# A change to a kernel

A Trainium2 kernel in raw Bass. Each change is traced through the code before it is run; then its result is given, and at the end why.

## The inputs

From the reference program:

~~~python
kernel_name = 'mk_cond_seq_d2_seqx_r4_b43e31'
~~~

The reference program's inputs, by name, type and shape:

~~~text
x: float32 [32, 256, 256]
cond_1024: float32 [32, 256]
L0_cond_w_norm1: float32 [256]
L0_cond_t1_w1: float32 [256, 256]
L0_cond_t1_b1: float32 [256]
L0_cond_t1_w2: float32 [256, 512]
L0_cond_t1_b2: float32 [512]
L0_cond_w_norm2: float32 [256]
L0_cond_t2_w1: float32 [256, 256]
L0_cond_t2_b1: float32 [256]
L0_cond_t2_w2: float32 [256, 512]
L0_cond_t2_b2: float32 [512]
L0_cond_wq: float32 [256, 256]
L0_cond_bq: float32 [256]
L0_cond_wk: float32 [256, 256]
L0_cond_bk: float32 [256]
L0_cond_wv: float32 [256, 256]
L0_cond_bv: float32 [256]
L0_cond_wo: float32 [256, 256]
L0_cond_bo: float32 [256]
L0_cond_w_gate: float32 [256, 1024]
L0_cond_w_up: float32 [256, 1024]
L0_cond_w_down: float32 [1024, 256]
L1_cond_ln_g: float32 [256]
L1_cond_ln_b: float32 [256]
L1_cond_Wg: float32 [256, 256]
L1_cond_bg: float32 [256]
L1_cond_Wb: float32 [256, 256]
L1_cond_bb: float32 [256]
L1_cond_Wqkv: float32 [768, 256]
L1_cond_bqkv: float32 [768]
L1_cond_Wp: float32 [256, 256]
L1_cond_bp: float32 [256]
L1_cond_W1: float32 [1024, 256]
L1_cond_b1: float32 [1024]
L1_cond_W2: float32 [256, 1024]
L1_cond_b2: float32 [256]
~~~

## The kernel

This version passes the check below. Parts that the changes do not touch are left out, as marked.

~~~python
from contextlib import ExitStack
import numpy as np
import concourse.bass as bass
from concourse import mybir
ALU = mybir.AluOpType
ACT = mybir.ActivationFunctionType
AX_X = mybir.AxisListType.X
F32 = mybir.dt.float32
F32R = mybir.dt.float32r
P = 128
B = 32
S = 256
D = 256
H = 16
HD = D // H
FF = 1024
KT = D // P
TT = S // P
FT = FF // P
PAIRS = FT // 2
# ... lines 21 to 23 left out
WCOLS = KT * 1024
EPS = 1e-5
RING = 3
FIRST_LOOPED, LAST_LOOPED = 3, 30
# ... lines 28 to 50 left out
class Events:
    def __init__(self, sem, layer):
# ... lines 53 to 55 left out
        self.gs_loaded = sem(f"gs_loaded{layer}")
        self.stack0 = sem(f"stack0{layer}")
        self.stack1 = sem(f"stack1{layer}")
        self.rows0 = sem(f"rows0{layer}")
        self.rows1 = sem(f"rows1{layer}")
        self.swapped = sem(f"swapped{layer}")
        self.s_made = sem(f"s_made{layer}")
        self.maxed = sem(f"maxed{layer}")
        self.t_made = sem(f"t_made{layer}")
        self.exped = sem(f"exped{layer}")
        self.pv_made = sem(f"pv_made{layer}")
        self.o_taken = sem(f"o_taken{layer}")
        self.o_turned = sem(f"o_turned{layer}")
        self.o_normed = sem(f"o_normed{layer}")
        self.a_turned = sem(f"a_turned{layer}")
        self.a_high = sem(f"a_high{layer}")
        self.a_low = sem(f"a_low{layer}")
        self.out_made = sem(f"out_made{layer}")
        self.res_added = sem(f"res_added{layer}")
        self.msA = sem(f"msA{layer}")
        self.rstdA = sem(f"rstdA{layer}")
        self.scaledA = sem(f"scaledA{layer}")
        self.turnedA = sem(f"turnedA{layer}")
        self.affineA = sem(f"affineA{layer}")
        self.highA = sem(f"highA{layer}")
        self.lowA = sem(f"lowA{layer}")
        self.msB = sem(f"msB{layer}")
        self.rstdB = sem(f"rstdB{layer}")
        self.scaledB = sem(f"scaledB{layer}")
        self.turnedB = sem(f"turnedB{layer}")
        self.affineB = sem(f"affineB{layer}")
        self.highB = sem(f"highB{layer}")
        self.lowB = sem(f"lowB{layer}")
        self.qk_made = sem(f"qk_made{layer}")
        self.qk_biased = sem(f"qk_biased{layer}")
        self.coss = sem(f"coss{layer}")
        self.sins = sem(f"sins{layer}")
        self.roped = sem(f"roped{layer}")
        self.qk_high = sem(f"qk_high{layer}")
        self.qk_low = sem(f"qk_low{layer}")
        self.v_made = sem(f"v_made{layer}")
        self.v_taken = sem(f"v_taken{layer}")
        self.m_turned = sem(f"m_turned{layer}")
        self.m_taken = sem(f"m_taken{layer}")
        self.gate_made = sem(f"gate_made{layer}")
        self.up_made = sem(f"up_made{layer}")
        self.gelued = sem(f"gelued{layer}")
        self.multed = sem(f"multed{layer}")
# ... lines 104 to 110 stand in the diff
        self.finished = sem(f"finished{layer}")
        self.link = sem(f"link{layer}")
def build_program(nc, x, w_all, w_small, vecs, condT, rows, tables, out):
    mid = nc.dram_tensor("mid", (B, S, D), F32, kind="Internal").ap()
    gs_rows = nc.dram_tensor("gs_rows", (B, 2 * D), F32, kind="Internal").ap()
    with ExitStack() as ctx:
        def sb(name, shape, dt=F32):
            return ctx.enter_context(nc.sbuf_tensor(name, shape, dt))
        def sem(name):
            return ctx.enter_context(nc.semaphore(name))
        wh = [sb(f"wh{c}", [P, WCOLS], F32R) for c in range(4)]
        wl = [sb(f"wl{c}", [P, WCOLS], F32R) for c in range(4)]
# ... lines 123 to 129 left out
        hid_h = sb("hid_h", [P, FT, S], F32R)
        hid_l = sb("hid_l", [P, FT, S], F32R)
        probs = sb("probs", [P, 2, TT, 4, S])
        val = sb("val", [P, RING, TT, H, HD + 1])
        rope = sb("rope", [P, 2, S])
        x_in = sb("x_in", [P, TT, D])
        x_res = sb("x_res", [P, TT, D])
        x_mid = sb("x_mid", [P, TT, D])
        x_ffn = sb("x_ffn", [P, TT, D])
        xn = sb("xn", [P, TT, D])
        nf = sb("nf", [P, KT, S])
        nah, nal = sb("nah", [P, KT, S], F32R), sb("nal", [P, KT, S], F32R)
        nbh, nbl = sb("nbh", [P, KT, S], F32R), sb("nbl", [P, KT, S], F32R)
        qk = sb("qk", [P, KT, 2, S])
        qk_sw = sb("qk_sw", [P, 2, S])
        qk_hl = sb("qk_hl", [P, KT, 4, S], F32R)
        gated = sb("gated", [P, 2, 2, S])
        oT = sb("oT", [P, 4, S])
# ... lines 148 to 154 left out
        attn = xn
        xnA = [x_in, qk_sw]
# ... lines 157 to 164 left out
        mxT = sb("mxT", [8, 2, S], F32R)
        st6 = [sb("st6a", [P, TT, 6]), sb("st6b", [P, TT, 6])]
        mv = [sb("mva", [P, TT, 2]), sb("mvb", [P, TT, 2])]
        ms = [sb("msa", [P, TT]), sb("msb", [P, TT])]
        rstd = [sb("rstda", [P, TT]), sb("rstdb", [P, TT])]
        mhalf = sb("mhalf", [P, TT])
        zero = sb("zero", [P, TT])
# ... lines 172 to 177 stand in the diff
        vectors_in = sem("vectors_in")
        staged = [sem(f"chunk{c}_in") for c in range(4)]
# ... lines 180 to 195 left out
        ev = [Events(sem, 0), Events(sem, 1)]
        def at(b):
            return slice(b, b + 1) if isinstance(b, int) else bass.ds(b, 1)
        def act_of(b):
            return not isinstance(b, int) or 0 <= b < B
        def wait(eng, s, b, per, c):
            if isinstance(b, int):
                if b >= B:
                    b, c = B - 1, per
# ... lines 205 to 207 left out
                eng.wait_ge(s, b + c)
            else:
# ... lines 210 to 227 stand in the diff
            uses = USES[L]
            u = [x[0] for x in uses].index(name)
            return d_bank[(m * len(uses) + u) % 3]
        def wait_dense(eng, L, i, name):
            uses = USES[L]
            n = len(uses)
            u = [x[0] for x in uses].index(name)
            for back in range(1, 2 * n):
                k = u - 3 * back
                it, slot = k // n, k % n
# ... lines 238 to 244 stand in the diff
                wait(eng, s, b, per, c)
                return
# ... lines 247 to 253 stand in the diff
                    step(r + j, (FIRST_LOOPED + j) % RING)
            for i in range(LAST_LOOPED, last_iteration(L) + 1):
                step(i, i % RING)
        block = ctx.enter_context(nc.Block())
# ... lines 258 to 269 stand in the diff
            pe.wait_ge(consts, 3)
            pe.wait_ge(vectors_in, 16 * 5)
            for net in range(2):
                for m in range(KT):
                    for k in range(KT):
                        last = mm(bank[0][:, (net * 2 + m) * B:(net * 2 + m + 1) * B],
# ... lines 276 to 306 left out
            for L in range(2):
                n = ev[L]
                ah, al = wh[0], wl[0]
# ... lines 310 to 348 left out
                def o_turn(i, m, b, tt):
                    o = dense(L, i, m, f"o{tt}")
                    wait(pe, n.o_taken, b, 4, 4)
                    wait_dense(pe, L, i, f"o{tt}")
                    for g in range(4):
                        last = turn(o[:, g * P:(g + 1) * P], oT[:, g, tt * P:(tt + 1) * P])
                    last.then_inc(n.o_turned, 1)
                def x_turn(i, m, b, name, src, ready, per, made):
                    o = dense(L, i, m, name)
                    wait(pe, ready, b, per, per)
                    wait_dense(pe, L, i, name)
                    for t in range(KT):
                        for tt in range(TT):
                            last = turn(o[:, t * S + tt * P:t * S + (tt + 1) * P], src[:, tt, t * P:(t + 1) * P])
                    last.then_inc(made, 1)
                def project_qk(i, m, b, t):
# ... lines 365 to 374 left out
                def project_v(i, m, b):
# ... lines 376 to 382 left out
                def project_out(i, m, b):
# ... lines 384 to 387 left out
                    for tt in range(TT):
# ... lines 389 to 391 left out
                        last = mm(o[:, tt * D:(tt + 1) * D], ones_r[:, :], obias[:, L, :], start=False, stop=True,
                                  skip_group_check=True)
                    last.then_inc(n.out_made, 1)
                def max_turn(i, m, b, half):
# ... lines 396 to 402 left out
                def ffn_in(i, m, b, name, w_h, w_l, p, made):
                    o = dense(L, i, m, name)
                    if name == "G0":
                        wait(pe, n.highB, b, 1, 1)
                        wait(pe, n.lowB, b, 1, 1)
                    wait_dense(pe, L, i, name)
                    for f in range(2):
                        c = (2 * p + f) * P
# ... lines 411 to 427 stand in the diff
                        if act_of(i):
                            scores(i, r_s, h)
                        if act_of(i - 1):
# ... lines 431 to 469 stand in the diff
            V = nc.vector
            links = [0]
# ... lines 472 to 534 left out
            for L in range(2):
# ... lines 536 to 550 left out
                def stats(b, which, src, made):
# ... lines 552 to 570 left out
                def scale_x(b, which, src, dst, ready, done):
# ... lines 572 to 579 left out
                def halves(b, hi, lo, ready, high, low, used):
                    wait(dve, ready, b, 2, 2)
                    used()
                    V.tensor_copy(hi[:, :, :], nf[:, :, :]).then_inc(high, 1)
                    wait(dve, high, b, 1, 1)
                    V.tensor_tensor(lo[:, :, :], nf[:, :, :], hi[:, :, :].bitcast(F32), ALU.subtract).then_inc(low, 1)
                def norm_o(i, m, b, tt):
# ... lines 587 to 598 left out
                def attn_low(i, m, b):
                    o = dense(L, i, m, "oT")
                    wait(dve, n.a_high, b, 1, 1)
                    wait(dve, n.out_made, b - 1, 1, 1)
                    V.tensor_tensor(atl[:, :, :], o[:, :].rearrange("p (t n) -> p t n", t=KT), ath[:, :, :].bitcast(F32),
                                    ALU.subtract).then_inc(n.a_low, 1)
                def add_res(i, m, b):
# ... lines 606 to 608 left out
                    if L == 0:
                        wait(dve, n.ffn_copied, b - 1, 1, 1)
                    else:
                        wait(dve, n.shifted, b - 1, 1, 1)
                    V.tensor_tensor(x_mid[:, :, :], o[:, :].rearrange("p (t n) -> p t n", t=TT), x_res[:, :, :],
                                    ALU.add).then_inc(n.res_added, 1)
                    wait(dve, n.res_added, b, 1, 1)
                def times_cos(b, t):
                    wait(dve, n.qk_biased, b, 4, 2 * t + 2)
                    wait(dve, n.swapped, b, 128, 64 * t + 64)
                    V.tensor_tensor(qk[:, t, :, :], qk[:, t, :, :], rope[:, 0:1, :].broadcast_to([P, 2, S]),
# ... lines 620 to 637 stand in the diff
                    wait(dve, n.up_made, b, 4, p + 1)
                    V.tensor_tensor(gated[:, p % 2, :, :], gated[:, p % 2, :, :], o[:, :].rearrange("p (t n) -> p t n", t=2),
                                    ALU.mult).then_inc(n.multed, 1)
                def hid_lower(b, p):
                    wait(dve, n.h_high, b, 4, p + 1)
                    V.tensor_tensor(hid_l[:, 2 * p:2 * p + 2, :], gated[:, p % 2, :, :], hid_h[:, 2 * p:2 * p + 2, :].bitcast(F32),
                                    ALU.subtract).then_inc(n.h_low, 1)
                def scale_row(b):
                    wait(dve, n.scaledB, b, 2, 2)
                    wait(dve, n.gs_loaded, b, 16, 16)
# ... lines 648 to 706 stand in the diff
            A = nc.scalar.activation
            act.wait_ge(vectors_in, 16 * 5)
# ... lines 709 to 719 left out
            for L in range(2):
# ... lines 721 to 733 left out
                def affine(i, m, b, name, which, made, done, free):
                    o = dense(L, i, m, name)
                    wait(act, made, b, 1, 1)
                    free()
                    for t in range(KT):
                        A(nf[:, t, :], o[:, t * S:(t + 1) * S], ACT.Identity, scale=mod[:, which, t, at(b)],
                          bias=mod[:, which + 1, t, at(b)]).then_inc(done, 1)
                def attn_high(i, m, b):
                    o = dense(L, i, m, "oT")
                    wait(act, n.a_turned, b, 1, 1)
                    wait(act, n.out_made, b - 1, 1, 1)
                    A(ath[:, :, :], o[:, :].rearrange("p (t n) -> p t n", t=KT), ACT.Copy).then_inc(n.a_high, 1)
# ... lines 746 to 756 stand in the diff
                          bias=vec[:, c:c + 1]).then_inc(n.qk_biased, 1)
                def qk_higher(b, t):
                    if L == 0:
                        wait(act, n.roped, b, 2, t + 1)
                    else:
                        wait(act, n.qk_biased, b, 4, 2 * t + 2)
                    wait(act, n.stack0 if t == 0 else n.stack1, b - 1, 96, 96)
                    A(qk_hl[:, t, 1:3, :], qk[:, t, :, :], ACT.Copy).then_inc(n.qk_high, 1)
                def take_m(i, m, b, half):
                    o = dense(L, i, m, "m" + "AB"[half])
                    wait(act, n.m_turned, b, 2, half + 1)
                    wait(act, n.rows0 if half == 0 else n.rows1, b - 1, 32, 32)
                    A(mxT[:, half, :], o[0:8, 0:S], ACT.Copy).then_inc(n.m_taken, 1)
                def take_v(i, m, b, r):
                    o = dense(L, i, m, "V")
                    wait(act, n.v_made, b, 1, 1)
                    wait(act, n.pv_made, b - RING, 4, 4)
                    A(val[:, r, :, :, 0:HD], o[:, :].rearrange("p (t h c) -> p t h c", t=TT, h=H),
                      ACT.Copy).then_inc(n.v_taken, 1)
                def gelu(i, m, b, p):
# ... lines 777 to 832 stand in the diff
            G = nc.gpsimd
            G.memset(ident[:, :], 0.0).then_inc(consts, 1)
            pool.wait_ge(consts, 2)
            G.affine_select(out=ident[:, :], in_=ident[:, :], compare_op=ALU.not_equal, fill=1.0, base=0,
                            pattern=[[-1, P]], channel_multiplier=1).then_inc(consts, 1)
            pool.wait_ge(presets, 2)
            for L in range(2):
                n = ev[L]
                def root(b, which, made, done, used, per):
                    wait(pool, made, b, 6, 6)
                    wait(pool, used, b - 1, per, per)
                    G.tensor_tensor(rstd[which][:, :], ms[which][:, :], mhalf[:, :], ALU.pow).then_inc(done, 1)
# ... lines 845 to 854 stand in the diff
                            wait(pool, n.gs_loaded, i - 2, 16, 16)
                            wait(pool, n.scaledB, i - 2, 2, 2)
                            wait(pool, n.stored, i - 3, 16, 16)
                            G.tensor_tensor(x_outs[1], x_mid[:, :, :], gs[:, 1:2, :].broadcast_to([P, TT, D]),
                                            ALU.add).then_inc(n.shifted, 1)
                            wait(pool, n.shifted, i - 2, 1, 1)
                            wait(pool, n.scaled_row, i - 2, 1, 1)
                            G.tensor_tensor(x_outs[1], x_outs[1], x_ffn[:, :, :], ALU.add).then_inc(n.finished, 1)
                    if L == 0:
# ... lines 864 to 869 stand in the diff
                            G.tensor_tensor(x_ffn[:, :, :], x_mid[:, :, :], zero[:, :].unsqueeze(2).broadcast_to([P, TT, D]),
                                            ALU.add).then_inc(n.ffn_copied, 1)
                run(pool, L, step)
        @block.sync
        def _(sp):
# ... lines 875 to 883 left out
            for L in range(2):
# ... lines 885 to 889 left out
                def load_x(b):
                    wait(sp, n.turnedA if L == 0 else n.scaledA, b - 1, 1 if L == 0 else 2, 1 if L == 0 else 2)
                    sp.dma_start(x_in[:, :, :], tokens(src, b)).then_inc(n.x_loaded, 16)
                def load_res(b):
                    wait(sp, n.res_added, b - 1, 1, 1)
                    sp.dma_start(x_res[:, :, :], tokens(src, b)).then_inc(n.res_loaded, 16)
                def load_gs(b):
                    wait(sp, n.finished, b - 1, 1, 1)
                    sp.dma_start(gs.rearrange("p a n -> p (a n)"),
# ... lines 899 to 906 stand in the diff
                    wait(sp, n.t_made, b - RING, H, H)
                    for par in range(2):
                        for piece, js in enumerate((slice(1, 3), slice(1, 4, 2), slice(0, 3, 2))):
                            p0 = 64 * par + HD * piece
                            sp.dma_start(stack[p0:p0 + HD, r, HALF * t:HALF * (t + 1), :, :].bitcast(F32),
                                         qk_hl[64 * par:64 * par + 64, t, js, :].bitcast(F32))\
                              .then_inc(n.stack0 if t == 0 else n.stack1, 16)
                def max_rows(b, r, half):
                    wait(sp, n.m_taken, b, 2, half + 1)
                    for par in range(2):
                        p0 = 64 * par + ROWS
                        sp.dma_start(stack[p0:p0 + 1, r, HALF * half:HALF * (half + 1), 0, :].bitcast(F32),
# ... lines 919 to 959 stand in the diff
                    for r in range(RING):
                        for par in range(2):
# ... lines 962 to 972 stand in the diff
def kernel(**inputs):
# ... lines 974 to 983 left out
    q1, k1, v1 = (qkv[:, :, j].reshape(D, D).T for j in range(3))
# ... lines 985 to 1021 left out
~~~

## The check

Each version is built for the chip and then run in the instruction-level simulator with its race detector on. The run must end, and the outputs must be finite and agree with the reference within bounds. A version can fail by a data race, a semaphore race, a deadlock, NaN or inf, wrong values, a read of memory that it has not written, or a refusal by the build. The simulator fills memory that was never written with NaN and refuses most reads of bytes that still belong to an earlier tile. The race detector takes semaphore waits and drains, with what follows from them, as order. Queue order serves between TensorE's matmuls and transposes, except in the row-tile case below; on another engine it does not order a compute instruction's write after an earlier compute instruction's read, whatever the distance. It also counts as data races, when nothing orders them, two engines on one PSUM bank and 32-partition quadrant, reads included; two matmuls from different row tiles of one tiling mode into one bank and quadrant; and two Pool instructions in which different Q7 cores both read or both write the same 16 partitions, the cores being counted from each operand's start partition. A wait on an engine's compute instruction covers its earlier compute instructions. Most reads of SBUF or PSUM bytes last written under another tensor's name are refused, padding included.

## Change 1, to the kernel above

~~~diff
--- before.py
+++ after.py
@@ -104,7 +104,8 @@
         self.h_high = sem(f"h_high{layer}")
         self.h_low = sem(f"h_low{layer}")
         self.down_made = sem(f"down_made{layer}")
-        self.ffn_added = sem(f"ffn_added{layer}")
+        self.ffn_added0 = sem(f"ffn_added0{layer}")
+        self.ffn_added1 = sem(f"ffn_added1{layer}")
         self.ffn_copied = sem(f"ffn_copied{layer}")
         self.shifted = sem(f"shifted{layer}")
         self.scaled_row = sem(f"scaled_row{layer}")
@@ -172,6 +173,7 @@
         turn_mark = sb("turn_mark", [P, 1])
         rc = sb("rc", [P, TT, H])
         x_outs = [x_ffn, gated[:, 1]]
+        swaps = [qk_sw[:, :, :], gated[:, 1]]
         gs = gated[:, 0]
         bank = [ctx.enter_context(nc.psum_tensor(f"bank{k}", [P, 512], F32)) for k in range(8)]
         s_bank, t_bank, o_bank, d_bank = bank[0:2], bank[2:4], bank[4], bank[5:8]
@@ -210,18 +212,19 @@
                 eng.wait_ge(s, b * per + c)
         def ring_uses(L):
             n = ev[L]
-            uses = [("o0", -2, n.o_normed, 2, 1), ("o1", -2, n.o_normed, 2, 2), ("TA", 1, n.affineA, 2, 2),
-                    ("oT", -2, n.a_low, 1, 1), ("q0", 1, n.qk_biased, 4, 2), ("out", -2, n.res_added, 1, 1),
-                    ("q1", 1, n.qk_biased, 4, 4)]
             if L == 0:
-                uses += [("TB", -2, n.affineB, 2, 2), ("dn", -3, n.ffn_added, 1, 1)]
-            uses += [("mA", 0, n.m_taken, 2, 1), ("V", 1, n.v_taken, 1, 1)]
-            if L == 0:
-                uses += [("G0", -2, n.gelued, 4, 1), ("U0", -2, n.multed, 4, 1)]
-            uses += [("mB", 0, n.m_taken, 2, 2)]
-            if L == 0:
-                for p in range(1, PAIRS):
-                    uses += [(f"G{p}", -2, n.gelued, 4, p + 1), (f"U{p}", -2, n.multed, 4, p + 1)]
+                uses = [("out", -2, n.res_added, 1, 1), ("d0", -3, n.ffn_added0, 1, 1), ("q0", 1, n.qk_biased, 4, 2),
+                        ("q1", 1, n.qk_biased, 4, 4), ("TB", -2, n.affineB, 2, 2), ("d1", -3, n.ffn_added1, 1, 1),
+                        ("mA", 0, n.m_taken, 2, 1), ("V", 1, n.v_taken, 1, 1), ("TA", 2, n.affineA, 2, 2),
+                        ("G0", -2, n.gelued, 4, 1), ("U0", -2, n.multed, 4, 1), ("mB", 0, n.m_taken, 2, 2),
+                        ("G1", -2, n.gelued, 4, 2), ("U1", -2, n.multed, 4, 2), ("o0", -1, n.o_normed, 2, 1),
+                        ("o1", -1, n.o_normed, 2, 2), ("G2", -2, n.gelued, 4, 3), ("U2", -2, n.multed, 4, 3),
+                        ("oT", -1, n.a_low, 1, 1), ("G3", -2, n.gelued, 4, 4), ("U3", -2, n.multed, 4, 4)]
+            else:
+                uses = [("q0", 1, n.qk_biased, 4, 2), ("o0", -2, n.o_normed, 2, 1), ("o1", -2, n.o_normed, 2, 2),
+                        ("q1", 1, n.qk_biased, 4, 4), ("oT", -2, n.a_low, 1, 1), ("V", 1, n.v_taken, 1, 1),
+                        ("out", -2, n.res_added, 1, 1), ("mA", 0, n.m_taken, 2, 1), ("TA", 2, n.affineA, 2, 2),
+                        ("mB", 0, n.m_taken, 2, 2)]
             return uses
         USES = [ring_uses(0), ring_uses(1)]
         def dense(L, i, m, name):
@@ -238,7 +241,7 @@
                 _, off, s, per, c = uses[slot]
                 b = i + it + off
                 if isinstance(i, int):
-                    if i + it < -1:
+                    if i + it < -2:
                         return
                     if not act_of(b):
                         continue
@@ -247,7 +250,7 @@
         def last_iteration(L):
             return 34 if L == 0 else 33
         def run(eng, L, step):
-            for i in range(-1, FIRST_LOOPED):
+            for i in range(-2, FIRST_LOOPED):
                 step(i, i % RING)
             with eng.Fori(FIRST_LOOPED, LAST_LOOPED - RING + 1, RING) as r:
                 for j in range(RING):
@@ -258,12 +261,12 @@
         @block.tensor
         def _(pe):
             mm = nc.tensor.matmul
-            def exact(o, pairs, start=True):
+            def exact(o, pairs, start=True, stop=True):
                 n = len(pairs)
                 for k, ((ah, al), (bh, bl)) in enumerate(pairs):
                     mm(o, ah, bh, start=start and k == 0, stop=False, skip_group_check=True)
                     mm(o, al, bh, start=False, stop=False, skip_group_check=True)
-                    last = mm(o, ah, bl, start=False, stop=k == n - 1, skip_group_check=True)
+                    last = mm(o, ah, bl, start=False, stop=stop and k == n - 1, skip_group_check=True)
                 return last
             def turn(o, a):
                 return mm(o, a, ident[:, :], start=True, stop=True, is_transpose=True)
@@ -411,17 +414,55 @@
                         last = exact(o[:, f * S:(f + 1) * S], [((w(w_h, k, c, c + P), w(w_l, k, c, c + P)),
                                                                (nbh[:, k, :], nbl[:, k, :])) for k in range(KT)])
                     last.then_inc(made, 1)
-                def ffn_out(i, m, b):
-                    o = dense(L, i, m, "dn")
-                    wait(pe, n.h_low, b, 4, 4)
-                    wait(pe, n.h_high, b, 4, 4)
-                    wait_dense(pe, L, i, "dn")
-                    for tt in range(TT):
-                        c = slice(tt * P, (tt + 1) * P)
-                        last = exact(o[:, tt * D:(tt + 1) * D], [((hid_h[:, k, c], hid_l[:, k, c]),
-                                                                 (wh[3][:, k * D:(k + 1) * D], wl[3][:, k * D:(k + 1) * D]))
-                                                                for k in range(FT)])
-                    last.then_inc(n.down_made, 1)
+                def ffn_out(i, m, b, tt, part):
+                    o = dense(L, i, m, f"d{tt}")
+                    if tt == 0 and part == 0:
+                        wait(pe, n.h_low, b, 4, 4)
+                        wait(pe, n.h_high, b, 4, 4)
+                    if part == 0:
+                        wait_dense(pe, L, i, f"d{tt}")
+                    c = slice(tt * P, (tt + 1) * P)
+                    for k in range(part * FT // 2, (part + 1) * FT // 2):
+                        last = exact(o[:, 0:D], [((hid_h[:, k, c], hid_l[:, k, c]),
+                                                  (wh[3][:, k * D:(k + 1) * D], wl[3][:, k * D:(k + 1) * D]))],
+                                     start=k == 0, stop=k == FT - 1)
+                    if part == 1:
+                        last.then_inc(n.down_made, 1)
+                def ffn_pair(i, m, p):
+                    if act_of(i - 2):
+                        ffn_in(i, m, i - 2, f"G{p}", wh[1], wl[1], p, n.gate_made)
+                        ffn_in(i, m, i - 2, f"U{p}", wh[2], wl[2], p, n.up_made)
+                def dense_work(i, m, h):
+                    if L == 0:
+                        if h == 0 and act_of(i - 2):
+                            project_out(i, m, i - 2)
+                        if h in (1, 3, 6, 8) and act_of(i - 3):
+                            ffn_out(i, m, i - 3, h // 6, h in (3, 8))
+                        if h in (2, 4) and act_of(i + 1):
+                            project_qk(i, m, i + 1, h // 4)
+                        if h == 5 and act_of(i - 2):
+                            x_turn(i, m, i - 2, "TB", xn, n.scaledB, TT, n.turnedB)
+                        if h == 9 and act_of(i):
+                            max_turn(i, m, i, 0)
+                        if h == 10 and act_of(i + 1):
+                            project_v(i, m, i + 1)
+                        if h == 13 and act_of(i + 2):
+                            x_turn(i, m, i + 2, "TA", xnA[L], n.scaledA, TT, n.turnedA)
+                    else:
+                        if h in (0, 3) and act_of(i + 1):
+                            project_qk(i, m, i + 1, h // 3)
+                        if h in (1, 2) and act_of(i - 2):
+                            o_turn(i, m, i - 2, h - 1)
+                        if h == 4 and act_of(i - 2):
+                            x_turn(i, m, i - 2, "oT", attn, n.o_normed, TT, n.a_turned)
+                        if h == 6 and act_of(i + 1):
+                            project_v(i, m, i + 1)
+                        if h == 7 and act_of(i - 2):
+                            project_out(i, m, i - 2)
+                        if h == 9 and act_of(i):
+                            max_turn(i, m, i, 0)
+                        if h == 11 and act_of(i + 2):
+                            x_turn(i, m, i + 2, "TA", xnA[L], n.scaledA, TT, n.turnedA)
                 def step(i, m):
                     r_s, r_t = m, (m - 1) % RING
                     for h in range(H):
@@ -431,39 +472,22 @@
                             scores_t(i - 1, r_t, h)
                             if h in (5, 9, 13):
                                 pv(i - 1, r_t, h // 4 - 1)
-                        if h == 0 and act_of(i - 2):
-                            o_turn(i, m, i - 2, 0)
-                        if h == 1 and act_of(i - 2):
-                            o_turn(i, m, i - 2, 1)
-                        if h == 2 and act_of(i + 1):
-                            x_turn(i, m, i + 1, "TA", xnA[L], n.scaledA, TT, n.turnedA)
-                        if h == 3 and act_of(i - 2):
-                            x_turn(i, m, i - 2, "oT", attn, n.o_normed, TT, n.a_turned)
-                        if h == 4 and act_of(i + 1):
-                            project_qk(i, m, i + 1, 0)
-                        if h == 5 and act_of(i - 2):
-                            project_out(i, m, i - 2)
-                        if h == 6 and act_of(i + 1):
-                            project_qk(i, m, i + 1, 1)
-                        if L == 0 and h == 8 and act_of(i - 2):
-                            x_turn(i, m, i - 2, "TB", xn, n.scaledB, TT, n.turnedB)
-                        if L == 0 and h == 8 and act_of(i - 3):
-                            ffn_out(i, m, i - 3)
-                        if h == 9 and act_of(i):
-                            max_turn(i, m, i, 0)
-                        if h == 12 and act_of(i + 1):
-                            project_v(i, m, i + 1)
-                    if L == 0 and act_of(i - 2):
-                        ffn_in(i, m, i - 2, "G0", wh[1], wl[1], 0, n.gate_made)
-                        ffn_in(i, m, i - 2, "U0", wh[2], wl[2], 0, n.up_made)
+                        dense_work(i, m, h)
+                    if L == 0:
+                        ffn_pair(i, m, 0)
                     if act_of(i):
                         max_turn(i, m, i, 1)
                     if act_of(i - 1):
                         pv(i - 1, r_t, 3)
-                    if L == 0 and act_of(i - 2):
-                        for p in range(1, PAIRS):
-                            ffn_in(i, m, i - 2, f"G{p}", wh[1], wl[1], p, n.gate_made)
-                            ffn_in(i, m, i - 2, f"U{p}", wh[2], wl[2], p, n.up_made)
+                    if L == 0:
+                        ffn_pair(i, m, 1)
+                        if act_of(i - 1):
+                            o_turn(i, m, i - 1, 0)
+                            o_turn(i, m, i - 1, 1)
+                        ffn_pair(i, m, 2)
+                        if act_of(i - 1):
+                            x_turn(i, m, i - 1, "oT", attn, n.o_normed, TT, n.a_turned)
+                        ffn_pair(i, m, 3)
                 run(pe, L, step)
         @block.vector
         def _(dve):
@@ -620,18 +644,17 @@
                                     ALU.mult).then_inc(n.coss, 1)
                 def times_sin(b, t):
                     wait(dve, n.swapped, b, 128, 64 * t + 64)
-                    V.tensor_tensor(qk_sw[:, :, :], qk_sw[:, :, :], rope[:, 1:2, :].broadcast_to([P, 2, S]),
-                                    ALU.mult).then_inc(n.sins, 1)
+                    V.tensor_tensor(swaps[t], swaps[t], rope[:, 1:2, :].broadcast_to([P, 2, S]), ALU.mult).then_inc(n.sins, 1)
                 def qk_lower(b, t):
                     wait(dve, n.qk_high, b, 2, t + 1)
                     V.tensor_tensor(qk_hl[:, t, 0:4:3, :], qk[:, t, :, :], qk_hl[:, t, 1:3, :].bitcast(F32),
                                     ALU.subtract).then_inc(n.qk_low, 1)
-                def add_ffn(i, m, b):
-                    o = dense(L, i, m, "dn")
-                    wait(dve, n.down_made, b, 1, 1)
-                    wait(dve, n.ffn_copied, b, 1, 1)
-                    V.tensor_tensor(x_ffn[:, :, :], o[:, :].rearrange("p (t n) -> p t n", t=TT), x_ffn[:, :, :],
-                                    ALU.add).then_inc(n.ffn_added, 1)
+                def add_ffn(i, m, b, tt):
+                    o = dense(L, i, m, f"d{tt}")
+                    wait(dve, n.down_made, b, 2, tt + 1)
+                    if tt == 0:
+                        wait(dve, n.ffn_copied, b, 1, 1)
+                    V.tensor_tensor(x_ffn[:, tt, :], o[:, 0:D], x_ffn[:, tt, :], ALU.add).then_inc(n.ffn_added1 if tt else n.ffn_added0, 1)
                 def gate_up(i, m, b, p):
                     o = dense(L, i, m, f"U{p}")
                     wait(dve, n.gelued, b, 4, p + 1)
@@ -648,59 +671,77 @@
                     V.tensor_tensor(xn2[:, :, :], xn2[:, :, :], gs[:, 0:1, :].broadcast_to([P, TT, D]),
                                     ALU.mult).then_inc(n.scaled_row, 1)
                 xn2 = x_ffn
+                def input_halves(i):
+                    def used(b=i + 1):
+                        wait(dve, n.v_made, b, 1, 1)
+                    halves(i + 2, nah, nal, n.affineA, n.highA, n.lowA, used)
+                def ffn_mult(i, m, p):
+                    if act_of(i - 2):
+                        gate_up(i, m, i - 2, p)
+                        hid_lower(i - 2, p)
+                def more_of_layer1(i, m, h):
+                    if h == 1 and act_of(i - 2):
+                        add_res(i, m, i - 2)
+                        stats(i - 2, 1, x_mid, n.msB)
+                    if h == 3 and act_of(i - 2):
+                        wait(dve, n.a_turned, i - 2, 1, 1)
+                        scale_x(i - 2, 1, x_mid, xn, n.rstdB, n.scaledB)
+                    if h in (5, 9) and act_of(i - 3):
+                        add_ffn(i, m, i - 3, h // 6)
+                    if h in (6, 8) and act_of(i + 1):
+                        times_cos(i + 1, h // 8)
+                        times_sin(i + 1, h // 8)
+                    if h == 7 and act_of(i - 2):
+                        def usedb(b=i - 3):
+                            wait(dve, n.up_made, b, 4, 4)
+                        halves(i - 2, nbh, nbl, n.affineB, n.highB, n.lowB, usedb)
+                    if h in (10, 12) and act_of(i + 1):
+                        qk_lower(i + 1, h // 12)
+                    if h == 10 and act_of(i + 2):
+                        stats(i + 2, 0, x_in, n.msA)
+                    if h == 12 and act_of(i + 2):
+                        scale_x(i + 2, 0, x_in, xnA[L], n.rstdA, n.scaledA)
+                def more_of_layer2(i, m, h):
+                    if h in (1, 2) and act_of(i - 2):
+                        norm_o(i, m, i - 2, h - 1)
+                    if h in (3, 6) and act_of(i + 1):
+                        qk_lower(i + 1, h // 6)
+                    if h == 5 and act_of(i - 2):
+                        attn_low(i, m, i - 2)
+                    if h == 6 and act_of(i + 2):
+                        stats(i + 2, 0, x_in, n.msA)
+                    if h == 8 and act_of(i - 2):
+                        add_res(i, m, i - 2)
+                        stats(i - 2, 1, x_mid, n.msB)
+                    if h == 9 and act_of(i + 2):
+                        wait(dve, n.turnedA, i + 1, 1, 1)
+                        scale_x(i + 2, 0, x_in, xnA[L], n.rstdA, n.scaledA)
+                    if h == 11 and act_of(i - 2):
+                        wait(dve, n.finished, i - 3, 1, 1)
+                        scale_x(i - 2, 1, x_mid, xn2, n.rstdB, n.scaledB)
+                        scale_row(i - 2)
+                    if h == 12 and act_of(i + 2):
+                        input_halves(i)
                 def step(i, m):
                     for h in range(H):
                         if act_of(i):
                             maxima(i, h)
-                        if h == 0 and act_of(i + 1):
-                            stats(i + 1, 0, x_in, n.msA)
-                        if h == 1:
-                            if act_of(i - 2):
-                                norm_o(i, m, i - 2, 0)
-                            if act_of(i + 1):
-                                if L == 1:
-                                    wait(dve, n.turnedA, i, 1, 1)
-                                scale_x(i + 1, 0, x_in, xnA[L], n.rstdA, n.scaledA)
-                        if h == 2 and act_of(i - 2):
-                            norm_o(i, m, i - 2, 1)
-                        if h == 3 and act_of(i + 1):
-                            def used(b=i):
-                                wait(dve, n.v_made, b, 1, 1)
-                            halves(i + 1, nah, nal, n.affineA, n.highA, n.lowA, used)
-                        if h == 4 and act_of(i - 2):
-                            attn_low(i, m, i - 2)
-                        if h == 6:
-                            if act_of(i - 2):
-                                add_res(i, m, i - 2)
-                                stats(i - 2, 1, x_mid, n.msB)
-                        if h == 7 and act_of(i - 2):
-                            if L == 0:
-                                wait(dve, n.a_turned, i - 2, 1, 1)
-                                scale_x(i - 2, 1, x_mid, xn, n.rstdB, n.scaledB)
-                            else:
-                                wait(dve, n.finished, i - 3, 1, 1)
-                                scale_x(i - 2, 1, x_mid, xn2, n.rstdB, n.scaledB)
-                                scale_row(i - 2)
-                        if L == 0 and h == 9 and act_of(i - 3):
-                            add_ffn(i, m, i - 3)
-                        if L == 0 and h == 8 and act_of(i + 1):
-                            times_cos(i + 1, 0)
-                            times_sin(i + 1, 0)
-                        if L == 0 and h == 10 and act_of(i - 2):
-                            def usedb(b=i - 3):
-                                wait(dve, n.up_made, b, 4, 4)
-                            halves(i - 2, nbh, nbl, n.affineB, n.highB, n.lowB, usedb)
-                        if L == 0 and h == 12 and act_of(i + 1):
-                            times_cos(i + 1, 1)
-                            times_sin(i + 1, 1)
-                        if h == (12 if L == 0 else 8) and act_of(i + 1):
-                            qk_lower(i + 1, 0)
-                        if h == (15 if L == 0 else 10) and act_of(i + 1):
-                            qk_lower(i + 1, 1)
-                    if L == 0 and act_of(i - 2):
-                        for p in range(PAIRS):
-                            gate_up(i, m, i - 2, p)
-                            hid_lower(i - 2, p)
+                        if L == 0:
+                            more_of_layer1(i, m, h)
+                        else:
+                            more_of_layer2(i, m, h)
+                    if L == 0:
+                        if act_of(i + 2):
+                            input_halves(i)
+                        ffn_mult(i, m, 0)
+                        ffn_mult(i, m, 1)
+                        if act_of(i - 1):
+                            norm_o(i, m, i - 1, 0)
+                            norm_o(i, m, i - 1, 1)
+                        ffn_mult(i, m, 2)
+                        if act_of(i - 1):
+                            attn_low(i, m, i - 1)
+                        ffn_mult(i, m, 3)
                 run(dve, L, step)
         @block.scalar
         def _(act):
@@ -746,11 +787,9 @@
                 def qk_bias(i, m, b, t):
                     o = dense(L, i, m, f"q{t}")
                     wait(act, n.qk_made, b, 2, t + 1)
-                    if L == 0 and t == 0:
-                        wait(act, n.roped, b - 1, 2, 2)
                     wait(act, n.qk_low, b - 1, 2, t + 1)
                     if L == 0 and t == 1:
-                        wait(act, n.roped, b, 2, 1)
+                        wait(act, n.h_low, b - 4, 4, 4)
                     for q in range(2):
                         c = V_BQK[L] + 2 * t + q
                         A(qk[:, t, q, :], o[:, q * S:(q + 1) * S], ACT.Identity,
@@ -777,56 +816,79 @@
                     o = dense(L, i, m, f"G{p}")
                     wait(act, n.gate_made, b, 4, p + 1)
                     wait(act, n.h_low, b, 4, p - 1)
+                    if p == 1:
+                        wait(act, n.roped, b + 3, 2, 2)
                     A(gated[:, p % 2, :, :], o[:, :].rearrange("p (t n) -> p t n", t=2), ACT.Gelu).then_inc(n.gelued, 1)
                 def hid_higher(b, p):
                     wait(act, n.multed, b, 4, p + 1)
-                    wait(act, n.down_made, b - 1, 1, 1)
+                    wait(act, n.down_made, b - 1, 2, 2)
                     A(hid_h[:, 2 * p:2 * p + 2, :], gated[:, p % 2, :, :], ACT.Copy).then_inc(n.h_high, 1)
+                def input_affine(i, m):
+                    def free_a(b=i + 1):
+                        wait(act, n.lowA, b, 1, 1)
+                        if L == 0:
+                            wait(act, n.lowB, b - 3, 1, 1)
+                    affine(i, m, i + 2, "TA", 0 if L == 0 else 4, n.turnedA, n.affineA, free_a)
+                def more_of_layer1(i, m, h):
+                    if h in (3, 5) and act_of(i + 1):
+                        qk_bias(i, m, i + 1, h // 5)
+                    if h == 6 and act_of(i - 2):
+                        def free_b(b=i + 1):
+                            wait(act, n.lowA, b, 1, 1)
+                        affine(i, m, i - 2, "TB", 2, n.turnedB, n.affineB, free_b)
+                    if h in (9, 11) and act_of(i + 1):
+                        qk_higher(i + 1, h // 11)
+                    if h == 10 and act_of(i):
+                        take_m(i, m, i, 0)
+                    if h == 11 and act_of(i + 1):
+                        take_v(i, m, i + 1, (m + 1) % RING)
+                    if h == 14 and act_of(i + 2):
+                        input_affine(i, m)
+                def more_of_layer2(i, m, h):
+                    if h in (1, 4) and act_of(i + 1):
+                        qk_bias(i, m, i + 1, h // 4)
+                    if h in (2, 5) and act_of(i + 1):
+                        qk_higher(i + 1, h // 5)
+                    if h == 4 and act_of(i - 2):
+                        attn_high(i, m, i - 2)
+                    if h == 7 and act_of(i + 1):
+                        take_v(i, m, i + 1, (m + 1) % RING)
+                    if h == 10 and act_of(i):
+                        take_m(i, m, i, 0)
+                    if h == 11 and act_of(i + 2):
+                        input_affine(i, m)
+                def ffn_gelu(i, m, p):
+                    if act_of(i - 2):
+                        gelu(i, m, i - 2, p)
+                def ffn_high(i, p):
+                    if act_of(i - 2):
+                        hid_higher(i - 2, p)
                 def step(i, m):
                     for h in range(H):
                         if act_of(i - 1):
                             exps(i - 1, h)
                             if h in (6, 10, 14):
                                 take_o(i - 1, h // 4 - 1)
-                        if h == 2 and act_of(i + 1):
-                            def free_a(b=i):
-                                wait(act, n.lowA, b, 1, 1)
-                                if L == 0:
-                                    wait(act, n.lowB, b - 3, 1, 1)
-                            affine(i, m, i + 1, "TA", 0 if L == 0 else 4, n.turnedA, n.affineA, free_a)
-                        if h == 3 and act_of(i - 2):
-                            attn_high(i, m, i - 2)
-                        if h == 5 and act_of(i + 1):
-                            qk_bias(i, m, i + 1, 0)
-                        if h == (9 if L == 0 else 7) and act_of(i + 1):
-                            qk_bias(i, m, i + 1, 1)
-                        if L == 1 and h == 7 and act_of(i + 1):
-                            qk_higher(i + 1, 0)
-                        if L == 1 and h == 9 and act_of(i + 1):
-                            qk_higher(i + 1, 1)
-                        if L == 0 and h == 9 and act_of(i - 2):
-                            def free_b(b=i + 1):
-                                wait(act, n.lowA, b, 1, 1)
-                            affine(i, m, i - 2, "TB", 2, n.turnedB, n.affineB, free_b)
-                        if h == 10 and act_of(i):
-                            take_m(i, m, i, 0)
-                        if L == 0 and h == 12 and act_of(i + 1):
-                            qk_higher(i + 1, 0)
-                        if h == 13 and act_of(i + 1):
-                            take_v(i, m, i + 1, (m + 1) % RING)
-                        if L == 0 and h == 14 and act_of(i + 1):
-                            qk_higher(i + 1, 1)
-                    if L == 0 and act_of(i - 2):
-                        gelu(i, m, i - 2, 0)
+                        if L == 0:
+                            more_of_layer1(i, m, h)
+                        else:
+                            more_of_layer2(i, m, h)
+                    if L == 0:
+                        ffn_gelu(i, m, 0)
                     if act_of(i):
                         take_m(i, m, i, 1)
                     if act_of(i - 1):
                         take_o(i - 1, 3)
-                    if L == 0 and act_of(i - 2):
-                        for p in range(PAIRS):
-                            hid_higher(i - 2, p)
-                            if p + 1 < PAIRS:
-                                gelu(i, m, i - 2, p + 1)
+                    if L == 0:
+                        ffn_high(i, 0)
+                        ffn_gelu(i, m, 1)
+                        ffn_high(i, 1)
+                        ffn_gelu(i, m, 2)
+                        if act_of(i - 1):
+                            attn_high(i, m, i - 1)
+                        ffn_high(i, 2)
+                        ffn_gelu(i, m, 3)
+                        ffn_high(i, 3)
                 run(act, L, step)
         @block.gpsimd
         def _(pool):
@@ -845,10 +907,10 @@
                 def rope_sum(b, t):
                     wait(pool, n.coss, b, 2, t + 1)
                     wait(pool, n.sins, b, 2, t + 1)
-                    G.tensor_tensor(qk[:, t, :, :], qk[:, t, :, :], qk_sw[:, :, :], ALU.add).then_inc(n.roped, 1)
+                    G.tensor_tensor(qk[:, t, :, :], qk[:, t, :, :], swaps[t], ALU.add).then_inc(n.roped, 1)
                 def step(i, m):
-                    if act_of(i + 1):
-                        root(i + 1, 0, n.msA, n.rstdA, n.scaledA, 2)
+                    if L == 1 and act_of(i + 2):
+                        root(i + 2, 0, n.msA, n.rstdA, n.scaledA, 2)
                     if act_of(i - 2):
                         root(i - 2, 1, n.msB, n.rstdB, n.scaledB, 2)
                         if L == 1:
@@ -864,6 +926,8 @@
                         if act_of(i + 1):
                             rope_sum(i + 1, 0)
                             rope_sum(i + 1, 1)
+                        if act_of(i + 2):
+                            root(i + 2, 0, n.msA, n.rstdA, n.scaledA, 2)
                         if act_of(i - 2):
                             wait(pool, n.stored, i - 3, 16, 16)
                             wait(pool, n.res_added, i - 2, 1, 1)
@@ -899,8 +963,9 @@
                                  gs_rows[at(b), :].partition_broadcast(P)).then_inc(n.gs_loaded, 16)
                 def swap(b, t):
                     wait(sp, n.qk_biased, b, 4, 2 * t + 2)
+                    wait(sp, n.roped, b - 1, 2, t + 1)
                     for q in range(4):
-                        sp.dma_start(qk_sw[32 * q:32 * q + 32, :, :],
+                        sp.dma_start(swaps[t][32 * q:32 * q + 32, :, :],
                                      qk[32 * (q ^ 1):32 * (q ^ 1) + 32, t, :, :]).then_inc(n.swapped, 16)
                 def build_stack(b, r, t):
                     wait(sp, n.qk_low, b, 2, t + 1)
@@ -919,41 +984,42 @@
                                      mxT[HALF * par:HALF * (par + 1), half, :].bitcast(F32))\
                           .then_inc(n.rows0 if half == 0 else n.rows1, 16)
                 def store(b):
-                    wait(sp, n.ffn_added if L == 0 else n.finished, b, 1, 1)
+                    wait(sp, n.ffn_added1 if L == 0 else n.finished, b, 1, 1)
                     sp.dma_start(tokens(dst, b), x_outs[L][:, :, :]).then_inc(n.stored, 16)
                 def step(i, m):
-                    if act_of(i + 2):
-                        load_x(i + 2)
                     if L == 0:
-                        if act_of(i + 1):
-                            swap(i + 1, 0)
+                        if act_of(i + 2):
+                            load_x(i + 2)
                         if act_of(i - 1):
                             load_res(i - 1)
                         if act_of(i + 1):
+                            swap(i + 1, 0)
                             swap(i + 1, 1)
                         if act_of(i - 3):
                             store(i - 3)
+                        if act_of(i + 1):
+                            build_stack(i + 1, (m + 1) % RING, 0)
                         if act_of(i):
                             max_rows(i, m, 0)
                         if act_of(i + 1):
-                            build_stack(i + 1, (m + 1) % RING, 0)
                             build_stack(i + 1, (m + 1) % RING, 1)
                     else:
-                        if act_of(i - 1):
-                            load_res(i - 1)
+                        if act_of(i + 2):
+                            load_x(i + 2)
+                        if act_of(i - 2):
+                            load_gs(i - 2)
                         if act_of(i + 1):
                             build_stack(i + 1, (m + 1) % RING, 0)
                             build_stack(i + 1, (m + 1) % RING, 1)
+                        if act_of(i - 1):
+                            load_res(i - 1)
+                        if act_of(i):
+                            max_rows(i, m, 0)
                         if act_of(i - 2):
                             store(i - 2)
-                        if act_of(i - 1):
-                            load_gs(i - 1)
-                        if act_of(i):
-                            max_rows(i, m, 0)
                     if act_of(i):
                         max_rows(i, m, 1)
                 if L == 0:
-                    load_x(0)
                     sp.wait_ge(split, 8)
                     sp.wait_ge(row_made, 1)
                     sp.wait_ge(consts, 3)
@@ -962,11 +1028,10 @@
                             p0 = 64 * par + ROWS
                             sp.dma_start(stack[p0:p0 + 1, r, :, 1, :].bitcast(F32), ones[0:SLOTS, :]).then_inc(ones_in, 16)
                 else:
-                    sp.wait_ge(ev[0].down_made, B)
+                    sp.wait_ge(ev[0].down_made, 2 * B)
                     sp.dma_start(stage2[:, :], w_all[4]).then_inc(staged2, 16)
                     sp.wait_ge(ev[0].stored, 16 * B)
                     sp.dma_start(bo_row, rows).then_inc(staged2, 16)
-                    load_x(0)
                 run(sp, L, step)
             sp.wait_ge(ev[1].stored, 16 * B)
     return nc
~~~

### Trace

1. Hunks in order.
 - Events: `ffn_added` becomes `ffn_added0`/`ffn_added1`.
 - Buffers: `swaps = [qk_sw[:, :, :], gated[:, 1]]`.
 - `ring_uses`: new orders, 21 uses in layer 0 and 10 in layer 1, on the three dense banks.
 - `wait_dense` and `run` start at iteration -2.
 - PE: `exact` gains `stop`; `ffn_out` is cut into (tt, part); new dense order.
 - DVE: `times_sin` uses `swaps[t]`; `add_ffn` works per tt; work is moved between slots.
 - ACT: `qk_bias` loses both `roped` waits and gains `h_low(b-4)` for t=1; `gelu` p=1 gains `roped(b+3)`; `down_made` counts 2 per b.
 - Pool: `rope_sum` reads `swaps[t]`; `root(i+2)` is moved.
 - SP: `swap` gains `roped(b-1)`; swap 0 and swap 1 are adjacent; `store`, `load_x`, `load_gs` change place.

2. Ring order, layer 0. The PE sequence is out, d0 part 0, q0, d0 part 1, q1, TB, d1, mA, V, TA, G0, U0, mB, G1, U1, o0, o1, G2, U2, oT, G3, U3. The first touches match the list. With n=21 the bank is u%3. Bank 0 holds out, q1, mA, G0, G1, o1, oT. Bank 1 holds d0, TB, V, U0, U1, G2, G3. Bank 2 holds q0, d1, TA, mB, o0, U2, U3. Can a looped wait compute a negative b at i=3? The predecessors reached with it=-1 are oT (b=3-1-1=1), G3 (b=0) and U3 (b=0). d0 and d1 are predecessors only with it=0, so b=0. No wait is hollow.

3. The split `ffn_out`. d0 sends k=0..3 at h=1 and k=4..7 at h=3, with `start=k==0`. q0 lies between them, in bank 2. The Trainium skill's PSUM page says a starting matmul clears the bits of its own bank and quadrants only, so the partial sum in bank 1 survives. d1 in bank 2 runs at h=6 and 8, with no other bank 2 user between. The group is intact.

4. i=-2 gives m=1, and only b=i+2=0 is active: `load_x(0)`, stats, root, scale, TA, affine, halves. The loop runs r=3,6,..,27, so i is at most 29; i+2=31 is inside B and i-3 is at least 0. `gelu` asks for `roped(b+3)` with b=27 at most, so 30. In the tail, b+3>=32 clamps to 31 with count 2. All are reachable.

5. `down_made` and x_ffn. `ffn_out` increments once per tt, so 2 per b. `hid_higher` waits `b - 1, 2, 2` and SP waits `2 * B`. `store` waits `ffn_added1`, the later of two DVE instructions, which covers the earlier one. Pool rewrites x_ffn only after `stored(i-3)`. This closes.

6. `gated[:, 1]` as a swap buffer. For b=i+1, swap 1 follows `qk_biased` count 4, and ACT issues that after `wait(act, n.h_low, b - 4, 4, 4)`, which is FFN batch i-3, finished at the end of step i-1. Its last readers, `hid_higher` and `hid_lower` with p=3, are covered, since `hid_lower` waits `h_high`. In the other direction, gelu p=1 of batch i-2 waits `roped(i+1)` at count 2, after Pool's read of `swaps[1]`. Both directions close.

7. WAR on `qk` after the removed waits. `qk_bias` for t still waits `qk_low(b-1, t+1)`. `qk_low` follows `qk_high`, which follows `roped`, which follows `coss`, and `times_cos` waits `swapped`. The old contents of qk[:, t] are no longer being read.

8. The second removed wait, `if L == 0 and t == 1: wait(act, n.roped, b, 2, 1)`, also held something else: bias 1 of b came after rope sum 0 of b, hence after swap 0 of b had landed and been used. SP's swap 1 waits for bias 1, so its four DMAs were issued only after swap 0's. What holds them now? SP runs `swap(i + 1, 0)` then `swap(i + 1, 1)`, and each `dma_start` does `.then_inc(n.swapped, 16)` on one shared semaphore.

9. Values for b=0, i=-1. Swap 0 waits `qk_biased >= 2` (`roped(-1)` names a batch before the first) and issues 4 DMAs, 64 in all. Swap 1 waits `qk_biased >= 4` and issues 4 more. The consumer is `wait(dve, n.swapped, b, 128, 64 * t + 64)`, so for t=0 it is `swapped >= 64`. With three DMAs of swap 0 landed (48) and one of swap 1 landed (16), the value is 64 while one 32-partition piece of qk_sw is missing. The Trainium skill's DMA page says completion is not FIFO per issuing engine and that two DMAs in flight sharing a semaphore can pass such a wait early.

10. Does another path order swap 1's issue after DVE's wait for 64? The `roped` wait in `swap` names b-1: `wait(sp, n.roped, b - 1, 2, t + 1)`. `qk_bias(b, 1)` needs `qk_made` 2, `qk_low(b-1)` and `h_low(b-4)`. PE's q1 at h=4 needs its bank predecessor `out`, released by `res_added` at DVE h=1. DVE's `times_cos(b, 0)` stands at h=6, after all of these. At i=-1 there are no scores or exps to pace ACT either. No printed line makes bias 1 or swap 1 depend on `coss`, `sins` or `roped` of the same b and t=0.

11. Same question at a middle trip, i=10, b=11. t=0 waits for 1408+64=1472. ACT bias 1 is at h=5, and SP may issue swap 1 as soon as that ends, while DVE can still be at h=5. Increments of swap 1 can again meet the 1472. The pattern recurs in every batch.

12. Other order checks, layer 0. SP's `store(i-3)` needs DVE h=9, and DVE h=8 needs only swap 1, issued before it. `build_stack` 0 needs `qk_low` at DVE h=10. Pool's rope sums precede `root(i+2)`, whose consumer is DVE h=12, after both times_sin slots. gelu p=1 waits on Pool rope sums that need only DVE h=8. No cycle appears.

13. Layer 1. `load_gs(i-2)` waits `finished(i-3)` from Pool step i-1. DVE h=11 needs `gs_loaded(i-2)`, early on SP in step i, and `store(i-2)` comes after `max_rows(i, m, 0)`. No cycle appears. For b=0 the overwrite of `gated[:, 0]` follows SP's `down_made >= 2 * B`, which implies that all `h_low` arrived.

14. Weighing. The banks, the accumulation split, gated[:, 1] and the queue orders close. The shared `swapped` semaphore does not: eight DMAs of two unordered groups feed it while DVE waits for the midpoint. It is present from batch 0 on. It also implies unordered reads of qk_sw, but the direct form is a wait that different increments can meet, and the increments of swap 1 are unordered with that wait. The forecast is a semaphore race, with a data race as the nearest alternative.

Verdict before the run: it fails with a semaphore race (chance of passing: 6 in 100).

### Result

The version failed with a semaphore race.

~~~text
SemaphoreRace: DVE (I-5739) waits for semaphore $134 swapped0 >= 64, which can be met by SP (I-10528) (incremented it to 16), SP (I-10529) (incremented it to 32), SP (I-10530) (incremented it to 48), SP (I-10531) (incremented it to 64) and also by SP (I-10533) (incremented it to 80), SP (I-10534) (incremented it to 96), SP (I-10535) (incremented it to 112), SP (I-10536) (incremented it to 128): on hardware the wait may pass after either.
~~~

## Trying a fix

Steps 8 to 11 found this fault. `swapped0 >= 64` on DVE can be met by I-10528 to I-10531, swap 0's four DMAs, or with help from I-10533 to I-10536, swap 1's four, once bias 1 no longer waits for `roped`. Each t needs its own semaphore.

~~~diff
--- before.py
+++ after.py
@@ -59,5 +59,5 @@
         self.rows0 = sem(f"rows0{layer}")
         self.rows1 = sem(f"rows1{layer}")
-        self.swapped = sem(f"swapped{layer}")
+        self.swapped = [sem(f"swapped{t}{layer}") for t in range(2 if layer == 0 else 0)]
         self.s_made = sem(f"s_made{layer}")
         self.maxed = sem(f"maxed{layer}")
@@ -640,9 +640,9 @@
                 def times_cos(b, t):
                     wait(dve, n.qk_biased, b, 4, 2 * t + 2)
-                    wait(dve, n.swapped, b, 128, 64 * t + 64)
+                    wait(dve, n.swapped[t], b, 64, 64)
                     V.tensor_tensor(qk[:, t, :, :], qk[:, t, :, :], rope[:, 0:1, :].broadcast_to([P, 2, S]),
                                     ALU.mult).then_inc(n.coss, 1)
                 def times_sin(b, t):
-                    wait(dve, n.swapped, b, 128, 64 * t + 64)
+                    wait(dve, n.swapped[t], b, 64, 64)
                     V.tensor_tensor(swaps[t], swaps[t], rope[:, 1:2, :].broadcast_to([P, 2, S]), ALU.mult).then_inc(n.sins, 1)
                 def qk_lower(b, t):
@@ -967,5 +967,5 @@
                     for q in range(4):
                         sp.dma_start(swaps[t][32 * q:32 * q + 32, :, :],
-                                     qk[32 * (q ^ 1):32 * (q ^ 1) + 32, t, :, :]).then_inc(n.swapped, 16)
+                                     qk[32 * (q ^ 1):32 * (q ^ 1) + 32, t, :, :]).then_inc(n.swapped[t], 16)
                 def build_stack(b, r, t):
                     wait(sp, n.qk_low, b, 2, t + 1)
~~~

Each wait now counts only the four DMAs of its own t, 64 per batch. The next batch's swap t follows `qk_biased`, hence `qk_low` of the previous batch, which DVE issues after the earlier waits. The swaps stay free to overlap. Layer 0 takes two semaphores and layer 1 none, so the total is unchanged. The risks are a left-out use of `swapped` and another fault among the moved uses, such as the shared `xn`. Chance of passing: 79 in 100.

The patched version passed the check.

The run bears out the cause: with one semaphore per t, counted 64 per batch, the check passes; the patched version was not run on a chip. The patch cures the fault and gives up nothing of the change: both swaps may still be in flight together. SP's second swap could instead wait for the first `coss` of its batch, at the cost of that overlap.

## Why change 1 failed

The rule is in the message and in the Trainium skill's DMA page: completion is not FIFO per issuing engine, and two DMAs in flight on one semaphore can pass a wait early. Before the change, bias 1 waited for `roped`, which held SP's second swap until DVE had passed its wait for the first. With that wait gone, a chip could read stale or partial swapped rows; harm on a chip was not run.

The trace in hindsight. Steps 8 to 10 decided it, and they hold: the removed wait, the shared semaphore, and no printed path that restores the order. The message confirms b=0.

Step 9 leans on left-out lines of `wait` for a batch before the first, and step 10 on the unprinted body of `project_qk`; the result agrees with both. The patched version keeps the bank order, the split accumulation and `gated[:, 1]` as a swap buffer, so within the check those closures in steps 2, 3 and 6 hold. The `qk_sw` reads of step 14 were not reported separately, and the per-t semaphores order them too.

To carry over. When a wait is removed so that two DMA groups can be in flight together, check whether they increment one semaphore on which a consumer waits at the midpoint; if so, give each group its own semaphore, or order the second group's issue after the midpoint wait or after the increments that this wait counts.
